# A change to a kernel

A Trainium2 kernel in raw Bass. Each change is traced through the code before it is run; then its result is given, and at the end why.

## The inputs

From the reference program:

~~~python
kernel_name = 'mk_seq_postln_d2_jaxref_r8_a54be9'
~~~

The reference program's inputs, by name, type and shape:

~~~text
L0_attn_x: float32 [2, 512, 512]
L0_attn_wq: float32 [512, 4096]
L0_attn_wk: float32 [512, 1024]
L0_attn_wv: float32 [512, 1024]
L0_attn_wo: float32 [4096, 512]
L0_ffn_W_gate: float32 [1376, 512]
L0_ffn_W_up: float32 [1376, 512]
L0_ffn_W_down: float32 [512, 1376]
L1_attn_Wq: float32 [512, 512]
L1_attn_Wk: float32 [512, 128]
L1_attn_Wv: float32 [512, 128]
L1_attn_Wo: float32 [512, 512]
L1_ffn_weight: float32 [512, 512]
L1_ffn_lora_A: float32 [8, 512, 16]
L1_ffn_lora_B: float32 [8, 16, 512]
L1_ffn_gw1: float32 [32, 512]
L1_ffn_gb1: float32 [32]
L1_ffn_ln_gamma: float32 [32]
L1_ffn_ln_beta: float32 [32]
L1_ffn_gw2: float32 [8, 32]
L1_ffn_gb2: float32 [8]
~~~

## The kernel

This version passes the check below. Parts that the changes do not touch are left out, as marked.

~~~python
from contextlib import ExitStack
import math
import numpy as np
import concourse.bass as bass
from concourse import mybir
from concourse.alu_op_type import AluOpType as ALU
F32 = mybir.dt.float32
F32R = mybir.dt.float32r
BF16 = mybir.dt.bfloat16
ACT = mybir.ActivationFunctionType
P = 128
BATCH, SEQ, D = 2, 512, 512
TOK = BATCH * SEQ
TILES = TOK // P
SEQ_TILES = SEQ // P
KC = D // P
# ... lines 17 to 34 left out
UNIT_PIECES = 5
# ... lines 36 to 51 left out
def aligned(at):
    return -(-at // 32) * 32
def weights_done(pair, kind, g, h=0):
# ... lines 55 to 65 left out
        mm = pe.matmul(out, a, b, start=(n == 0), stop=(n == len(steps) - 1))
# ... lines 67 to 76 left out
        self.xT_at = at
# ... lines 78 to 103 left out
def attention0(nc, t, x_T, weight_stream, x_rows, cos_T, sin_T, masks, ident_in, feed_weights, psum):
    ctx = ExitStack()
    with ctx:
        def sb(name, shape, dt=F32):
            return ctx.enter_context(nc.sbuf_tensor(name, shape, dt))
        sem = lambda name: ctx.enter_context(nc.semaphore(name))
# ... lines 110 to 112 left out
        wo_hi, wo_lo = (sb(f"wo_{n}", [P, 2, GROUP0, D], F32R) for n in ("hi", "lo"))
        first_out = nc.alloc_sbuf_tensor_at("first_out", [P, GROUP0, D], F32, offset=wo_at + 4 * GROUP0 * D)
        first_v = nc.alloc_sbuf_tensor_at("first_v", [P, 2, D], F32, offset=wo_at + 4 * 3 * GROUP0 * D)
        qT_hi, qT_lo = (sb(f"qT_{n}", [P, 2, GROUP0, SEQ], F32R) for n in ("hi", "lo"))
        kT_hi, kT_lo = (sb(f"kT_{n}", [P, 2, SEQ], F32R) for n in ("hi", "lo"))
        v_hi, v_lo = (sb(f"v_{n}", [P, TILES, 2 * P], F32R) for n in ("hi", "lo"))
# ... lines 119 to 121 left out
        wq_hi, wq_lo = (sb(f"wq_{n}", [P, GROUP0, KC, P], F32R) for n in ("hi", "lo"))
        assert aligned(nc.sbuf_base) >= feed.early_end
        wk_hi, wk_lo = (sb(f"wk_{n}", [P, KC, P], F32R) for n in ("hi", "lo"))
        wv_hi, wv_lo = (sb(f"wv_{n}", [P, KC, 2, P], F32R) for n in ("hi", "lo"))
# ... lines 126 to 128 left out
        pT_hi, pT_lo = (sb(f"pT_{n}", [P, 2, GROUP0 * P], F32R) for n in ("hi", "lo"))
        oT_at = aligned(nc.sbuf_base)
        oT_hi, oT_lo = (sb(f"oT_{n}", [P, 2, GROUP0 * P], F32R) for n in ("hi", "lo"))
# ... lines 132 to 134 left out
        turned = sb("turned", [P, 2, SEQ])
# ... lines 136 to 141 left out
        inv_sum = sb("inv_sum", [P, 2, GROUP0])
        gate = sb("gate", [P, 2])
        rows, ident = t["rows"], t["ident"]
        ps_s, ps_a, ps_t = psum[0:2], psum[2:4], psum[4:6]
        ps_o, ps_y = psum[6], psum[7]
# ... lines 147 to 155 left out
        turned_done, sin_done, cos_done = sem("turned_done"), sem("sin_done"), sem("cos_done")
        roped, rope_hi, rope_lo = sem("roped"), sem("rope_hi"), sem("rope_lo")
        v_ready, v_hi_done, v_lo_done = sem("v_ready"), sem("v_hi_done"), sem("v_lo_done")
        scored, masked, max_done = sem("scored"), sem("masked"), sem("max_done")
        exp_done, inv_done, probs_done = sem("exp_done"), sem("inv_done"), sem("probs_done")
        pT_ready, pT_hi_done, pT_lo_done = sem("pT_ready"), sem("pT_hi_done"), sem("pT_lo_done")
# ... lines 162 to 241 left out
        def _(act):
# ... lines 243 to 268 left out
            def rope_high(i, a, first=False):
                u, piece = divmod(a, UNIT_PIECES)
# ... lines 271 to 273 left out
            def high_values(i, tile):
                act.wait_ge(v_ready, TILES * i + tile + 1)
                act.activation(v_hi[:, tile % TILES, :], ps_t[1][:, 0:2 * P], ACT.Copy).then_inc(v_hi_done, 1)
            def exps(i, s):
                act.wait_ge(max_done, SLOTS * i + s + 1)
                width = key_tiles(s % 4)[1] * P
# ... lines 280 to 389 left out
        def _(pool):
# ... lines 391 to 417 left out
            def normalise(i, s):
                width = key_tiles(s % 4)[1] * P
# ... lines 420 to 431 left out
        def _(dve):
# ... lines 433 to 452 left out
            def rope_low(i, a, first=False):
                u, piece = divmod(a, UNIT_PIECES)
                hi = kT_hi[:, u % 2, :] if piece == 0 else qT_hi[:, u % 2, piece - 1, :]
                lo = kT_lo[:, u % 2, :] if piece == 0 else qT_lo[:, u % 2, piece - 1, :]
                dve.wait_ge(rope_hi, PAIR_PIECES * i + a + 1)
                dve.tensor_tensor(lo, turned_at(a, first), hi.bitcast(F32), ALU.subtract).then_inc(rope_lo, 1)
            def low_values(i, tile):
                dve.wait_ge(v_hi_done, TILES * i + tile + 1)
                dve.tensor_tensor(v_lo[:, tile % TILES, :], ps_t[1][:, 0:2 * P],
                                  v_hi[:, tile % TILES, :].bitcast(F32), ALU.subtract).then_inc(v_lo_done, 1)
            def mask_rows(i, s):
                width = key_tiles(s % 4)[1] * P
# ... lines 465 to 478 left out
            def normalise(i, s):
                invert(i, s)
                dve.wait_ge(inv_done, SLOTS * i + s + 1)
                width = key_tiles(s % 4)[1] * P
# ... lines 483 to 600 left out
        def _(pe):
            def project(i, a, steps=(0, 3 * KC), arriving=False):
                u, piece = divmod(a, UNIT_PIECES)
# ... lines 604 to 611 left out
                for n in range(*steps):
# ... lines 613 to 615 left out
                    mm = pe.matmul(ps_a[a % 2][:, :], w[hi][:, k, :], part[:, k, cols], start=(n == 0),
# ... lines 617 to 628 left out
            def scores(i, s):
# ... lines 630 to 633 left out
                for pair in range(2):
                    if s >= 1:
                        pe.wait_ge(masked, GROUP0 * (SLOTS * i + s - 1) + 2 * pair + 2)
                    for h in (2 * pair, 2 * pair + 1):
# ... lines 638 to 640 left out
                        for n, (q, k) in enumerate(steps):
                            mm = pe.matmul(ps_s[pair][:, (h % 2) * 2 * P:((h % 2) * 2 + count) * P], q[:, u % 2, h, at],
                                           k[:, u % 2, keys], start=(n == 0), stop=(n == 2))
                    mm.then_inc(scored, 1)
            def turn_probs(i, s, last):
                pe.wait_ge(probs_done, GROUP0 * (SLOTS * i + s + 1))
                for kb in range(key_tiles(s % 4)[1]):
# ... lines 648 to 650 left out
                    for h in range(GROUP0):
                        mm = pe.transpose(ps_t[kb][:, h * P:(h + 1) * P], probs[:, s % 2, h, kb * P:(kb + 1) * P],
# ... lines 653 to 674 left out
            def turn_x(n):
                for k in range(KC):
                    mm = pe.transpose(psum[4 + n][:, k * P:(k + 1) * P], rows[:, SEQ_TILES + n, k * P:(k + 1) * P], ident[:, :])
# ... lines 678 to 743 left out
def layout0(inputs):
# ... lines 745 to 750 left out
    def add(pair, n):
# ... lines 752 to 760 left out
    for pair in range(PAIRS):
# ... lines 762 to 775 left out
class Norm:
    def __init__(self, ctx, nc, name, rows, ident, eps, eps_set, transposed=True):
        sb = lambda n, shape: ctx.enter_context(nc.sbuf_tensor(f"{name}_{n}", shape, F32))
        sem = lambda n: ctx.enter_context(nc.semaphore(f"{name}_{n}"))
        self.rows, self.ident = rows, ident
# ... lines 781 to 786 left out
        self.sqrt_done, self.inv_done, self.normed = sem("sqrt_done"), sem("inv_done"), sem("normed")
        if transposed:
            self.turned, self.hi_done, self.lo_done = sem("turned"), sem("hi_done"), sem("lo_done")
# ... lines 790 to 807 left out
    def turn(self, pe, t):
# ... lines 809 to 811 left out
        for k in range(KC):
            mm = pe.transpose(self.banks[t % 2][:, k * P:(k + 1) * P], self.rows[:, t, k * P:(k + 1) * P], self.ident[:, :])
# ... lines 814 to 818 left out
        at = slice(t * P, (t + 1) * P)
# ... lines 820 to 824 left out
class Ahead:
    def __init__(self, nc, at, weights_at, banks, sems):
        def put(name, shape, at, dt=F32):
            return nc.alloc_sbuf_tensor_at("a1_" + name, shape, dt, offset=at)
        self.at, self.weights_at, self.banks = at, weights_at, banks
        self.xT = put("xT", [P, KC, 2, TOK], at, F32R)
        self.xT_hi, self.xT_lo = self.xT[:, :, 0, :], self.xT[:, :, 1, :]
        width = D + 2 * D // 4
        self.w_hi = put("w_hi", [P, KC, width], weights_at, F32R)
        self.w_lo = put("w_lo", [P, KC, width], weights_at + 4 * KC * width, F32R)
        self.raw_at = weights_at + 8 * KC * width
# ... lines 836 to 848 left out
def feed_forward0(nc, t, weight_stream, w_qkv, cos_in, sin_in, mask_in, psum):
    ctx = ExitStack()
    with ctx:
        sem = lambda name: ctx.enter_context(nc.semaphore(name))
# ... lines 853 to 949 left out
        def _(pe):
# ... lines 951 to 972 left out
            def down(tile, some, done=None):
                at = slice(tile * P, (tile + 1) * P)
                for f in some:
                    for h, w in ((hT_hi, wd_hi), (hT_hi, wd_lo), (hT_lo, wd_hi)):
                        mm = pe.matmul(ps_y[tile % 2][:, :], h[:, f, at], w[:, f, :], start=(f == 0 and h is hT_hi and w is wd_hi),
# ... lines 978 to 1000 left out
HEADS1, KV1 = 32, 8
HD1 = D // HEADS1
GROUP1 = HEADS1 // KV1
SCALE1 = HD1 ** -0.5
PARTS = 3
PAIR_ROWS = 2 * HD1
STACK = PARTS * PAIR_ROWS
UNITS1 = KV1 * BATCH
SLOTS1 = UNITS1 * GROUP1
KVW = 2 * KV1 * HD1
GROUP_COLS = GROUP1 * HD1
# ... lines 1012 to 1015 left out
PIECES = 3
TURNED_AT = {0: (0, 0), 1: (1, 0), 3: (1, 3 * P), 2: (2, 0)}
TURNED_WIDTH = (SEQ, SEQ, 2 * P)
# ... lines 1019 to 1029 stand in the diff
PARTS_AFTER = {0: [], 1: [0], 2: [1], 3: [2], 4: [3, 4], 5: [5], 6: [6]}
PART_BANKS = (4, 5, 4, 5, 4, 5, 4, 7, 7, 7)
# ... lines 1032 to 1041 left out
AHEAD = 6
def attention1(nc, t, w_o, w_f1, lora_b_in, small_in, result, psum):
    ctx = ExitStack()
    with ctx:
        def sb(name, shape, dt=F32):
            return ctx.enter_context(nc.sbuf_tensor("a1_" + name, shape, dt))
        sem = lambda name: ctx.enter_context(nc.semaphore("a1_" + name))
        rows, ident = t["rows"], t["ident"]
        def over(name, shape, at, dt=F32):
            return nc.alloc_sbuf_tensor_at("f1_" + name, shape, dt, offset=at)
        ahead = t["next"]
        xT_at = ahead.at
        xT, xT_hi, xT_lo, w_hi, w_lo = ahead.xT, ahead.xT_hi, ahead.xT_lo, ahead.w_hi, ahead.w_lo
        assert aligned(nc.sbuf_base) == xT_at
        sb("xT_place", [P, KC, 2, TOK])
        qT_hi, qT_lo = (sb(f"qT_{n}", [P, KC, TOK], F32R) for n in ("hi", "lo"))
        kT_at = aligned(nc.sbuf_base)
        kT_hi, kT_lo = (sb(f"kT_{n}", [P, TOK], F32R) for n in ("hi", "lo"))
        stack_at = aligned(nc.sbuf_base)
        q_stack = sb("q_stack", [P, 2, 2, SEQ], F32R)
        k_stack = sb("k_stack", [P, 2, 2, SEQ], F32R)
        assert aligned(nc.sbuf_base) == ahead.weights_at
        sb("w_place", [P, 2, KC, D + KVW])
        wo_hi, wo_lo = w_hi[:, :, 0:D], w_lo[:, :, 0:D]
# ... lines 1066 to 1098 stand in the diff
        h = sb("h", [P, TILES, GATE_H])
        hT = sb("hT", [P, 2, P])
        taken = [by_at]
        def over_by(name, shape, dt=F32):
            at = taken[0]
            taken[0] = aligned(at + 4 * math.prod(shape[1:]))
            return over(name, shape, at, dt)
# ... lines 1106 to 1119 left out
        names, at = {}, 0
        for name, width in SMALL.items():
            names[name] = small[:, at:at + width]
            at += width
        norm = t["norms"][1]
# ... lines 1125 to 1131 stand in the diff
        ps_gates = [psum[1][:, P:P + 4 * EXPERTS], psum[6][:, P:P + 4 * EXPERTS]]
        ps_count = psum[6][:, 2 * P:2 * P + 2 * EXPERTS]
        constants_in, weight_in, w_hi_done, w_lo_done = ahead.constants_in, ahead.weight_in, ahead.w_hi_done, ahead.w_lo_done
        pads_set = sem("pads_set")
# ... lines 1136 to 1150 stand in the diff
        side_hi_done, side_lo_done = sem("side_hi_done"), sem("side_lo_done")
        main_hi_done, main_lo_done = sem("main_hi_done"), sem("main_lo_done")
# ... lines 1153 to 1156 left out
        low_turned_done, low_hi_done, low_lo_done = sem("low_turned"), sem("low_hi_done"), sem("low_lo_done")
# ... lines 1158 to 1160 left out
        half = HD1 // 2
# ... lines 1162 to 1180 left out
        def _(sp):
# ... lines 1182 to 1184 left out
            def load_keys(u, version, arrived):
                b, g = divmod(u, KV1)
                for part, source in enumerate((kT_hi, kT_lo, kT_hi)):
                    to = part * PAIR_ROWS + version * HD1
                    sp.dma_start(k_stack[to:to + HD1, u % 2, version, :].bitcast(F32),
                                 source[g * HD1:(g + 1) * HD1, b * SEQ:(b + 1) * SEQ].bitcast(F32)).then_inc(arrived, 16)
            def load_queries(u, pair, arrived):
                b, g = divmod(u, KV1)
                first = (g % 2) * GROUP_COLS + pair * PAIR_ROWS
                for part, source in enumerate((qT_hi, qT_hi, qT_lo)):
                    sp.dma_start(q_stack[part * PAIR_ROWS:(part + 1) * PAIR_ROWS, u % 2, pair, :].bitcast(F32),
                                 source[first:first + PAIR_ROWS, g // 2, b * SEQ:(b + 1) * SEQ].bitcast(F32)).then_inc(arrived, 16)
# ... lines 1197 to 1203 left out
            sp.wait_ge(pads_set, 1)
            sp.wait_ge(part_lo, TURNS_OF[0])
            load_stacks(0)
            load_stacks(1)
            for u in range(2, UNITS1):
                if u == KV1:
                    sp.wait_ge(part_lo, TURNS_OF[1])
                sp.wait_ge(scored, PIECES * GROUP1 * (u - 1))
# ... lines 1212 to 1215 left out
                if u == KV1:
                    sp.wait_ge(w_lo_done, 3 * KC)
                    sp.dma_start(side_raw[:, :, :], w_f1.rearrange("k p c -> p k c")[:, :, D:]).then_inc(side_in, 16)
# ... lines 1219 to 1226 stand in the diff
            sp.wait_ge(stored, 16 * TILES)
        @block.scalar
        def _(act):
            norm.root(act, TILES - 1)
# ... lines 1231 to 1263 stand in the diff
                copy_values(tile)
                for j in PARTS_AFTER[tile]:
# ... lines 1266 to 1274 stand in the diff
                u, h = divmod(s, GROUP1)
# ... lines 1276 to 1289 stand in the diff
            def low_rows(tile):
                act.wait_ge(h_copied, tile + 1)
                act.activation(low[:, tile, :], ps_side[tile % 2][:, GATE_H:GATE_H + LORA], ACT.Copy).then_inc(low_copied, 1)
# ... lines 1293 to 1296 left out
            def turned_gates(part):
                act.wait_ge(gate_steps, 2 * part + 1)
                act.activation(hT[:, part, :], ps_hT[part], ACT.Relu).then_inc(hT_done, 1)
# ... lines 1300 to 1302 left out
                               scale=last.inv_deviation[:, tile:tile + 1]).then_inc(last.normed, 1)
            for tile in range(4):
# ... lines 1305 to 1313 stand in the diff
                    if tile == 2:
                        act.wait_ge(main_lo_done, KC)
# ... lines 1316 to 1335 left out
            for part in range(2):
                act.wait_ge(low_turned_done, part + 1)
                act.activation(low_T_hi[:, part * 512:(part + 1) * 512], ps_low[part][:, :], ACT.Copy).then_inc(low_hi_done, 1)
# ... lines 1339 to 1344 left out
        def _(pool):
            def out_weight(n):
                hi, lo, raw = out_half(n)
                pool.wait_ge(weight_in[n // 2], 32)
# ... lines 1349 to 1392 stand in the diff
                pool.tensor_copy(side_hi[:, k, :], side_raw[:, k, :]).then_inc(side_hi_done, 1)
# ... lines 1394 to 1411 stand in the diff
                    raise_diagonal(s - SIDE_SLOT - KC)
# ... lines 1413 to 1419 stand in the diff
        @block.vector
        def _(dve):
            ahead.add_row(dve, rows, norm, TILES - 1)
            norm.scale(dve, TILES - 1)
            dve.wait_ge(constants_in, 48)
            def rotate(tile):
                q_in = ps_q[tile][:, 0:D].rearrange("p (h d) -> p h d", d=HD1)
                k_in = ps_kv[tile][:, 0:KV1 * HD1].rearrange("p (h d) -> p h d", d=HD1)
                c, s_ = cos[:, tile % SEQ_TILES, :], sin[:, tile % SEQ_TILES, :]
# ... lines 1429 to 1431 left out
                for source, n, at in ((q_in, HEADS1, 0), (k_in, KV1, D)):
# ... lines 1433 to 1436 left out
                    for to, of in ((slice(0, half), slice(half, HD1)), (slice(half, HD1), slice(0, half))):
                        dve.tensor_tensor(out[:, :, to], source[:, :, of],
                                          s_[:, to].rearrange("p (a d) -> p a d", a=1).broadcast_to([P, n, half]),
                                          ALU.mult).then_inc(sin_done, 1)
            def low_part(j):
                dve.wait_ge(part_hi, j + 1)
                hi, lo, turned = part_tiles(j)
                dve.tensor_tensor(lo, turned, hi.bitcast(F32), ALU.subtract).then_inc(part_lo, 1)
            def maxima(s):
                if s >= GROUP1:
                    dve.wait_ge(pT_ready, PIECES * (s - GROUP1 + 1))
                for qt in ROW_TILES:
                    bank, at = SCORES_AT[qt]
                    seen = (qt + 1) * P
                    dve.wait_ge(scored, PIECES * s + bank + 1)
# ... lines 1452 to 1478 stand in the diff
                    norm.split_low(dve, TILES - 2 + tile)
                for j in PARTS_AFTER[tile]:
                    low_part(j)
# ... lines 1482 to 1498 stand in the diff
                instruction.then_inc(step_done, 1)
                dve.wait_ge(step_done, steps[0])
            def each_of(ap, n, width):
                return ap.rearrange("p (a c) -> p a c", a=1).broadcast_to([P, n, width])
            def each_column(ap, width, n):
                return ap.rearrange("p (t a) -> p t a", a=1).broadcast_to([P, n, width])
            def low_out(tile):
                at = slice(tile * P, (tile + 1) * P)
                dve.wait_ge(out_hi, tile + 1)
                dve.tensor_tensor(outT_lo[:, :, at], out_bank(tile), outT_hi[:, :, at].bitcast(F32),
                                  ALU.subtract).then_inc(out_lo, 1)
            def add_output(tile):
                dve.wait_ge(y_ready, tile + 1)
                dve.tensor_tensor(rows[:, tile, :], ps_y[tile % 2][:, :], rows[:, tile, :], ALU.add).then_inc(y_added, 1)
# ... lines 1513 to 1515 left out
            def shift_last(tile):
                one = slice(tile, tile + 1)
                dve.wait_ge(last.sqrt_done, tile + 1)
                dve.reciprocal(last.inv_deviation[:, one], last.deviation[:, one]).then_inc(last.inv_done, 1)
                dve.wait_ge(last.inv_done, tile + 1)
                dve.scalar_tensor_tensor(shift[:, one], last.mean_var[:, tile, 0:1], -1.0, last.inv_deviation[:, one],
                                         ALU.mult, ALU.mult).then_inc(shifted, 1)
            def gate_rows(tile):
                dve.wait_ge(side_ready, tile + 1)
                dve.tensor_tensor(h[:, tile, :], ps_side[tile % 2][:, 0:GATE_H], names["gb1"], ALU.add).then_inc(h_copied, 1)
# ... lines 1526 to 1528 left out
            def gate_scale(tile):
# ... lines 1530 to 1534 left out
                dve.tensor_tensor(h[:, tile, :], h[:, tile, :], names["beta"], ALU.add).then_inc(h_done, 1)
            def choose(part):
                tiles = range(4 * part, 4 * part + 4)
                some = slice(4 * part, 4 * part + 4)
                dve.wait_ge(gate_steps, 2 * part + 2)
# ... lines 1540 to 1547 left out
                step(dve.tensor_copy(top_at[:, some, :], top_index[:, some, :]))
                dve.tensor_tensor(gap[:, some], top[:, some, 1], top[:, some, 0], ALU.subtract).then_inc(choice_done, 1)
                for n in range(2):
                    found = dve.tensor_tensor(chosen[:, n, some, :], each_column(top_at[:, some, n], EXPERTS, 4),
                                              each_of(names["index"], 4, EXPERTS), ALU.is_equal)
                step(found)
                dve.tensor_reduce(count[:, part, :, :].rearrange("p n e -> p (n e)"),
# ... lines 1555 to 1561 stand in the diff
            for tile in range(TILES):
                add_output(tile)
# ... lines 1564 to 1599 left out
            for part in range(2):
                some = slice(4 * part, 4 * part + 4)
# ... lines 1602 to 1618 left out
        def _(pe):
            def turn_part(j):
# ... lines 1621 to 1627 left out
                if j == 7:
                    pe.wait_ge(sin_done, 4 * TILES)
                elif j >= 8:
                    pe.wait_ge(part_lo, j)
                elif j >= 2:
                    pe.wait_ge(part_lo, j - 1)
                for k, piece in enumerate(pieces):
                    mm = pe.transpose(ps_part[j][:, k * P:(k + 1) * P], piece, ident[:, :])
                mm.then_inc(part_ready, 1)
            def scores(s):
# ... lines 1638 to 1644 left out
                for piece, tiles in enumerate(((3,), (2, 0), (1,))):
                    if s >= 1:
                        pe.wait_ge(max_done, SEQ_TILES * (s - 1) + maxima_before(tiles[-1]))
                    for n, qt in enumerate(tiles):
                        at = SCORES_AT[qt][1]
                        mm = pe.matmul(ps_s[piece][:, at:at + (qt + 1) * P],
                                       q_stack[0:STACK, u % 2, h // 2, qt * P:(qt + 1) * P],
                                       k_stack[0:STACK, u % 2, h % 2, 0:(qt + 1) * P], start=True, stop=True,
                                       skip_group_check=True)
                    mm.then_inc(scored, 1)
            def turn(s):
                pe.wait_ge(exp_done, SEQ_TILES * (s + 1))
# ... lines 1657 to 1699 stand in the diff
                at = slice(tile * P, (tile + 1) * P)
                pe.wait_ge(norm.lo_done, tile + 1)
# ... lines 1702 to 1708 left out
                three(pe, ps_kv[tile][:, 0:KVW], [(xT_hi[:, k, at], xT_lo[:, k, at], w_hi[:, k, D:], w_lo[:, k, D:])
# ... lines 1710 to 1712 left out
                if tile == 2:
                    pe.wait_ge(ahead.y_added, TILES)
                for j in PARTS_AFTER.get(tile, []):
                    turn_part(j)
                if tile == TILES - 2:
                    pe.wait_ge(v_done, TILES - 2)
# ... lines 1719 to 1739 stand in the diff
                    mm = pe.transpose(ps_out[tile % 2][:, k * P:(k + 1) * P], o_tok[:, tile, k * P:(k + 1) * P],
                                      ident[:, :])
                mm.then_inc(out_turned, 1)
            def project_out(tile):
# ... lines 1744 to 1746 left out
                at = slice(tile * P, (tile + 1) * P)
# ... lines 1748 to 1756 left out
            def main(tile):
                at = slice(tile * P, (tile + 1) * P)
                for k in range(KC):
                    for a, b in ((xT_hi, main_hi), (xT_hi, main_lo), (xT_lo, main_hi)):
                        pe.matmul(ps_main[tile % AHEAD][:, :], a[:, k, at], b[:, k, :],
                                  start=(k == 0 and a is xT_hi and b is main_hi), stop=False)
            def turn_gates(part):
                pe.wait_ge(h_done, 4 * part + 4)
                pe.transpose(ps_hT[part], h[:, 4 * part:4 * part + 4, :].rearrange("p t c -> p (t c)"),
                             ident[:, :]).then_inc(gate_steps, 1)
            def gate(part):
                pe.wait_ge(hT_done, part + 1)
                pe.matmul(ps_gates[part], hT[:, part, :], names["gw2"], start=True, stop=True).then_inc(gate_steps, 1)
            def low_rank(tile):
                at = slice(tile * P, (tile + 1) * P)
                for a, b in ((low_T_hi, b_hi), (low_T_hi, b_lo), (low_T_lo, b_hi)):
                    mm = pe.matmul(ps_main[tile % AHEAD][:, :], a[:, at], b[:, :], start=False, stop=(a is low_T_lo))
                mm.then_inc(sum_ready, 1)
# ... lines 1775 to 1786 stand in the diff
                    norm2.turn(pe, tile - 2)
                if tile == 3:
# ... lines 1789 to 1805 left out
            main(4)
            pe.wait_ge(low_copied, TILES - 1)
# ... lines 1808 to 1814 stand in the diff
                               start=(part == 0), stop=(part == 1))
            mm.then_inc(counted, 1)
            main(1)
            pe.wait_ge(low_copied, TILES)
            for part in range(2):
                pe.wait_ge(weighted, part + 1)
                for j in range(4):
                    mm = pe.transpose(ps_low[part][:, j * P:(j + 1) * P], low[:, 4 * part + j, :], ident[:, :])
                mm.then_inc(low_turned_done, 1)
# ... lines 1824 to 1855 left out
def program(nc, a, out):
    with ExitStack() as ctx:
        rows = ctx.enter_context(nc.sbuf_tensor("rows", [P, TILES, D], F32))
        ident = ctx.enter_context(nc.sbuf_tensor("identity", [P, P], F32))
        psum = [ctx.enter_context(nc.psum_tensor(f"bank{n}", [P, 512], F32)) for n in range(8)]
# ... lines 1861 to 1865 left out
        sem = lambda name: ctx.enter_context(nc.semaphore(name))
# ... lines 1867 to 1886 left out
~~~

## The check

Each version is built for the chip and then run in the instruction-level simulator with its race detector on. The run must end, and the outputs must be finite and agree with the reference within bounds. A version can fail by a data race, a semaphore race, a deadlock, NaN or inf, wrong values, a read of memory that it has not written, or a refusal by the build. The simulator fills memory that was never written with NaN and refuses most reads of bytes that still belong to an earlier tile.

## Change 1, to the kernel above

~~~diff
--- before.py
+++ after.py
@@ -1019,11 +1019,12 @@
 KEY_TILES = (0, 1, 3, 2)
 HEAD_PROBS = 2 * SEQ + 2 * P
 STACK_DMAS = 16 * (2 * PARTS + 2 * PARTS)
-HALF = P // 2
-ONE_AT = 2 * HD1
-PAIRS1 = 2 * UNITS1
+RING = 6
+VALUE_COLS = HD1 + 2
+HEAD_ROWS = P // GROUP1
+APPLY_KEYS = ((0, 3), (1, 2))
 SIDE_SLOT = 44
-AHEAD_SCORES, AHEAD_MAXIMA, AHEAD_EXPS, BEHIND_APPLY = 3, 2, 1, 1
+AHEAD_SCORES, AHEAD_MAXIMA, AHEAD_EXPS = 3, 2, 1
 CONSTANTS = 3
 TURNS = [("q", 0), ("q", 1), ("q", 2), ("q", 3), ("k", 0), ("q", 4), ("q", 5), ("q", 6), ("q", 7), ("k", 1)]
 TURNS_OF = {0: 5, 1: 10}
@@ -1066,33 +1067,34 @@
         staged_at = aligned(nc.sbuf_base)
         assert staged_at == ahead.raw_at
         staged = sb("staged", [P, 2, D + KVW])
-        v_now = sb("v_now", [P, 2, SEQ_TILES, 3 * HALF], F32R)
+        free_at = aligned(nc.sbuf_base)
+        assert free_at + 4 * 3 * D <= ahead.raw_at + 4 * KC * (D + KVW)
         cos, sin, mask = ahead.cos, ahead.sin, ahead.mask
         sb("tables_place", [P, (ahead.end - aligned(nc.sbuf_base)) // 4])
         q_tok = sb("q_tok", [P, TILES, D])
         k_tok_at = aligned(nc.sbuf_base)
         k_tok = sb("k_tok", [P, TILES, KV1 * HD1])
-        v_tok = sb("v_tok", [P, UNITS1, SEQ_TILES, HD1])
+        v_flat = sb("v_tok", [P, UNITS1 * SEQ_TILES * VALUE_COLS + HEAD_ROWS])
+        v_tok = v_flat[:, 0:UNITS1 * SEQ_TILES * VALUE_COLS].rearrange("p (u t c) -> p u t c", u=UNITS1, t=SEQ_TILES)
         o_tok = q_tok
         probs = sb("probs", [P, GROUP1, HEAD_PROBS])
-        flat, pT_size = xT[:, :, :, :].rearrange("p k h c -> p (k h c)"), 2 * PIECES * SEQ
-        pT_hi, pT_lo = (flat[:, n * pT_size:(n + 1) * pT_size].rearrange("p (n a c) -> p n a c", n=2, a=PIECES)
-                        for n in range(2))
-        pT_raw_at = aligned(nc.sbuf_base)
-        pT_raw = sb("pT_raw", [P, 2, SEQ])
+        pT = over("pT", [P, RING, HEAD_PROBS], xT_at)
+        b_at = aligned(nc.sbuf_base)
+        sb("b_place", [P, 2, D])
         oT_now = sb("oT_now", [P, SEQ])
-        o_sum = sb("o_sum", [P, SEQ_TILES, 2, HD1])
         by_at = aligned(nc.sbuf_base)
         by_cos, by_sin = sb("by_cos", [P, D + KV1 * HD1]), sb("by_sin", [P, D + KV1 * HD1])
         neg_max = sb("neg_max", [P, GROUP1, SEQ_TILES])
-        inv_sum = sb("inv_sum", [P, SEQ_TILES, 2])
+        inv_sum = sb("inv_sum", [P, SEQ_TILES, GROUP1])
         outT_hi, outT_lo = qT_hi, qT_lo
         side_hi, side_lo = w_hi[:, :, D:], w_lo[:, :, D:]
         side_raw = over("side_raw", [P, KC, SIDE], staged_at)
         b_raw = over("b_raw", [P, D], staged_at + 4 * KC * SIDE)
-        main_raw = [over(f"main_raw{n}", [P, 2, D], xT_at + 4 * (2 * pT_size + n * 2 * D)) for n in range(2)]
+        main_first = over("main_first", [P, 1, D], xT_at + 4 * RING * HEAD_PROBS)
+        main_rest = over("main_rest", [P, KC - 1, D], free_at)
+        main_raw = [main_first[:, 0, :]] + [main_rest[:, k, :] for k in range(KC - 1)]
         main_hi, main_lo = (over(f"main_{n}", [P, KC, D], stack_at + 4 * KC * D * i, F32R) for i, n in enumerate(("hi", "lo")))
-        b_hi, b_lo = (over(f"b_{n}", [P, D], pT_raw_at + 4 * D * i, F32R) for i, n in enumerate(("hi", "lo")))
+        b_hi, b_lo = (over(f"b_{n}", [P, D], b_at + 4 * D * i, F32R) for i, n in enumerate(("hi", "lo")))
         low_T_hi, low_T_lo = (over(f"low_T_{n}", [P, TOK], k_tok_at + 4 * TOK * i, F32R) for i, n in enumerate(("hi", "lo")))
         small = sb("small", [P, sum(SMALL.values())])
         low = sb("low", [P, TILES, LORA])
@@ -1125,7 +1127,7 @@
         norm2 = t["norms"][2].attach(psum[4:6], xT_hi, xT_lo)
         last = t["norms"][3]
         ps_q, ps_kv, ps_part = [psum[n] for n in Q_BANKS], [psum[n] for n in KV_BANKS], [psum[n] for n in PART_BANKS]
-        ps_s, ps_t, ps_o, ps_turn = psum[0:3], psum[3:6], psum[6], psum[7]
+        ps_s, ps_t, ps_o = psum[0:3], psum[3:6], psum[6:8]
         ps_out, ps_y, ps_side = psum[0:2], psum[2:4], psum[6:8]
         ps_main, ps_low = psum[0:6], psum[6:8]
         ps_hT = [psum[1][:, 0:P], psum[6][:, 0:P]]
@@ -1136,15 +1138,12 @@
         qkv_ready, sin_done, v_done = sem("qkv_ready"), sem("sin_done"), sem("v_done")
         tok_done = sem("tok_done")
         part_ready, part_hi, part_lo = sem("part_ready"), sem("part_hi"), sem("part_lo")
-        v_hi_done, v_lo_done = sem("v_hi_done"), sem("v_lo_done")
         first_stack_in = sem("first_stack_in")
         stack_in = [sem(f"stack_in{n}") for n in range(2)]
         scored, max_done, exp_done = sem("scored"), sem("max_done"), sem("exp_done")
-        pT_ready, pT_copied = sem("pT_ready"), sem("pT_copied")
-        pT_hi_done, pT_hi_pool = sem("pT_hi_done"), sem("pT_hi_pool")
-        pT_lo_dve, pT_lo_pool = sem("pT_lo_dve"), sem("pT_lo_pool")
+        pT_ready, pT_dve, pT_act = sem("pT_ready"), sem("pT_dve"), sem("pT_act")
         applied, o_read, o_turned = sem("applied"), sem("o_read"), sem("o_turned")
-        inv_done, low_read, summed, finished = sem("inv_done"), sem("low_read"), sem("summed"), sem("finished")
+        inv_done, finished = sem("inv_done"), sem("finished")
         out_turned, out_hi, out_lo = sem("out_turned"), sem("out_hi"), sem("out_lo")
         y_ready, y_added = sem("y_ready"), sem("y_added")
         side_in, main_in = sem("side_in"), sem("main_in")
@@ -1219,8 +1218,8 @@
                     sp.dma_start(b_raw[:, :], lora_b_in).then_inc(side_in, 16)
                 if u == KV1 + 1:
                     sp.dma_start(small[:, :], small_in).then_inc(main_in, 16)
-                    for n in range(2):
-                        sp.dma_start(main_raw[n][:, :, :], w_f1[2 * n:2 * n + 2].rearrange("k p c -> p k c")[:, :, 0:D]).then_inc(main_in, 16)
+                    for place, some in ((main_first, slice(0, 1)), (main_rest, slice(1, KC))):
+                        sp.dma_start(place[:, :, :], w_f1[some].rearrange("k p c -> p k c")[:, :, 0:D]).then_inc(main_in, 16)
             for tile in range(TILES):
                 sp.wait_ge(last.normed, tile + 1)
                 sp.dma_start(result[tile * P:(tile + 1) * P, :], rows[:, tile, :]).then_inc(stored, 16)
@@ -1231,33 +1230,26 @@
             def copy_values(tile):
                 b, at = divmod(tile, SEQ_TILES)
                 act.wait_ge(sin_done, 4 * (tile + 1))
-                act.activation(v_tok[:, b * KV1:(b + 1) * KV1, at, :],
+                act.activation(v_tok[:, b * KV1:(b + 1) * KV1, at, 0:HD1],
                                ps_kv[tile][:, KV1 * HD1:KVW].rearrange("p (g d) -> p g d", d=HD1),
                                ACT.Copy).then_inc(v_done, 1)
             def high_part(j):
                 act.wait_ge(part_ready, j + 1)
                 hi, _, turned = part_tiles(j)
                 act.activation(hi, turned, ACT.Copy).then_inc(part_hi, 1)
-            def high_values(u):
-                if u >= 2:
-                    act.wait_ge(applied, GROUP1 * (u - 1))
-                act.activation(v_now[:, u % 2, :, HALF:HALF + HD1], v_tok[:, u, :, :],
-                               ACT.Copy).then_inc(v_hi_done, 1)
             def exps(s):
                 h = s % GROUP1
                 for qt in ROW_TILES:
                     act.wait_ge(max_done, SEQ_TILES * s + maxima_before(qt))
                     act.activation(row_probs(s, qt), row_probs(s, qt), ACT.Exp, bias=neg_max[:, h, qt:qt + 1],
                                    scale=-1.0).then_inc(exp_done, 1)
-            def high_turned(s):
-                if s >= 2:
-                    act.wait_ge(applied, s - 1)
-                act.wait_ge(pT_ready, PIECES * s + 1)
-                act.activation(pT_raw[:, s % 2, :], ps_t[0][:, :], ACT.Copy).then_inc(pT_copied, 1)
+            def copy_turned(s):
+                if s >= RING:
+                    act.wait_ge(applied, 2 * ((s - RING) // GROUP1 + 1))
                 for piece in (1, 2):
-                    width = TURNED_WIDTH[piece]
+                    width, at = TURNED_WIDTH[piece], piece * SEQ
                     act.wait_ge(pT_ready, PIECES * s + piece + 1)
-                    act.activation(pT_hi[:, s % 2, piece, 0:width], ps_t[piece][:, 0:width], ACT.Copy).then_inc(pT_hi_done, 1)
+                    act.activation(pT[:, s % RING, at:at + width], ps_t[piece][:, 0:width], ACT.Copy).then_inc(pT_act, 1)
             for tile in range(TILES - 1):
                 if tile < 2:
                     norm.high(act, TILES - 2 + tile)
@@ -1266,9 +1258,6 @@
                     high_part(j)
                 if tile == SEQ_TILES + 1:
                     act.wait_ge(v_done, SEQ_TILES)
-                    act.wait_ge(pads_set, 3)
-                    high_values(0)
-                    high_values(1)
                 if tile == TILES - 2:
                     exps(0)
             for s in range(SLOTS1 + 2):
@@ -1276,14 +1265,12 @@
                 if s + AHEAD_EXPS < SLOTS1:
                     exps(s + AHEAD_EXPS)
                 if s < SLOTS1:
-                    high_turned(s)
+                    copy_turned(s)
                 if s == 0:
                     copy_values(TILES - 1)
                     act.wait_ge(v_done, TILES)
                 if s in PARTS_IN_LOOP:
                     high_part(PARTS_IN_LOOP[s])
-                if h == 2 and 2 <= u + 1 < UNITS1:
-                    high_values(u + 1)
             def high_out(tile):
                 act.wait_ge(out_turned, tile + 1)
                 act.activation(outT_hi[:, :, tile * P:(tile + 1) * P], out_bank(tile), ACT.Copy).then_inc(out_hi, 1)
@@ -1305,9 +1292,8 @@
                 high_out(tile)
             act.wait_ge(main_raised, KC)
             for k in range(KC):
-                act.activation(main_hi[:, k, :], main_raw[k // 2][:, k % 2, :], ACT.Copy).then_inc(main_hi_done, 1)
+                act.activation(main_hi[:, k, :], main_raw[k], ACT.Copy).then_inc(main_hi_done, 1)
             act.wait_ge(side_in, 32)
-            act.wait_ge(pT_lo_pool, SLOTS1)
             act.activation(b_hi[:, :], b_raw[:, :], ACT.Copy).then_inc(main_hi_done, 1)
             for tile in range(TILES):
                 if tile >= 2:
@@ -1349,44 +1335,17 @@
                 pool.tensor_copy(hi, raw).then_inc(w_hi_done, 1)
                 pool.wait_ge(w_hi_done, KC + n + 1)
                 pool.tensor_tensor(lo, raw, hi.bitcast(F32), ALU.subtract).then_inc(w_lo_done, 1)
-            def low_values(u):
-                pool.wait_ge(v_hi_done, u + 1)
-                at = v_now[:, u % 2, :, HALF:HALF + 2 * HD1]
-                pool.tensor_tensor(at[:, :, HD1:2 * HD1], v_tok[:, u, :, :], at[:, :, 0:HD1].bitcast(F32),
-                                   ALU.subtract).then_inc(v_lo_done, 1)
             pool.memset(k_stack[:, :, :, :].bitcast(F32), 0.0).then_inc(pads_set, 1)
-            pool.memset(v_now[:, :, :, :].bitcast(F32), 0.0).then_inc(pads_set, 1)
-            pool.wait_ge(pads_set, 2)
-            pool.memset(v_now[:, :, :, HALF + ONE_AT:HALF + ONE_AT + 1].bitcast(F32), 1.0).then_inc(pads_set, 1)
+            pool.memset(v_flat[:, :], 1.0).then_inc(pads_set, 1)
             def turn_rows(tile):
                 pool.wait_ge(sin_done, 4 * (tile + 1))
                 pool.tensor_tensor(q_tok[:, tile, :], by_cos[:, 0:D], by_sin[:, 0:D], ALU.add).then_inc(tok_done, 1)
                 pool.tensor_tensor(k_tok[:, tile, :], by_cos[:, D:], by_sin[:, D:], ALU.add).then_inc(tok_done, 1)
             for tile in range(TILES - 1):
                 turn_rows(tile)
-                if tile == SEQ_TILES + 1:
-                    low_values(0)
-                    low_values(1)
-            def low_turned(s):
-                if s >= 2:
-                    pool.wait_ge(applied, s - 1)
-                pool.wait_ge(pT_copied, s + 1)
-                pool.tensor_copy(pT_hi[:, s % 2, 0, :], pT_raw[:, s % 2, :]).then_inc(pT_hi_pool, 1)
-                pool.wait_ge(pT_hi_pool, s + 1)
-                pool.tensor_tensor(pT_lo[:, s % 2, 0, :], pT_raw[:, s % 2, :], pT_hi[:, s % 2, 0, :].bitcast(F32),
-                                   ALU.subtract).then_inc(pT_lo_pool, 1)
-            def finish(n):
-                u, pair = divmod(n, 2)
-                b, g = divmod(u, KV1)
-                at = g * GROUP_COLS + pair * PAIR_ROWS
-                pool.wait_ge(summed, n + 1)
-                pool.tensor_tensor(o_tok[:, b * SEQ_TILES:(b + 1) * SEQ_TILES, at:at + PAIR_ROWS].rearrange(
-                    "p t (h d) -> p t h d", d=HD1), o_sum[:, :, :, :],
-                                   inv_sum[:, :, :].rearrange("p t (h a) -> p t h a", a=1).broadcast_to(
-                                       [P, SEQ_TILES, 2, HD1]), ALU.mult).then_inc(finished, 1)
             def raise_diagonal(k):
                 pool.wait_ge(main_in, 48)
-                diagonal = main_raw[k // 2][:, k % 2, k * P:(k + 1) * P]
+                diagonal = main_raw[k][:, k * P:(k + 1) * P]
                 pool.tensor_tensor(diagonal, diagonal, ident[:, :], ALU.add).then_inc(main_raised, 1)
             def side_weight(k):
                 pool.wait_ge(side_in, 32)
@@ -1394,18 +1353,11 @@
                 pool.wait_ge(side_hi_done, k + 1)
                 pool.tensor_tensor(side_lo[:, k, :], side_raw[:, k, :], side_hi[:, k, :].bitcast(F32),
                                    ALU.subtract).then_inc(side_lo_done, 1)
-            for s in range(SLOTS1 + 2):
-                u, h = divmod(s, GROUP1)
-                if s < SLOTS1:
-                    low_turned(s)
-                if s == 0:
-                    turn_rows(TILES - 1)
+            turn_rows(TILES - 1)
+            for s in range(2, SLOTS1):
+                pool.wait_ge(pT_dve, s)
                 if s in OUT_SLOTS:
                     out_weight(OUT_SLOTS.index(s))
-                if s % 2 == 1 and s >= 3:
-                    finish((s - 3) // 2)
-                if h == 2 and 2 <= u + 1 < UNITS1:
-                    low_values(u + 1)
                 if SIDE_SLOT <= s < SIDE_SLOT + KC:
                     side_weight(s - SIDE_SLOT)
                 if SIDE_SLOT + KC <= s < SIDE_SLOT + 2 * KC:
@@ -1413,7 +1365,7 @@
             pool.memset(ones[:, :], 1.0).then_inc(pads_set, 1)
             for k in range(KC):
                 pool.wait_ge(main_hi_done, k + 1)
-                pool.tensor_tensor(main_lo[:, k, :], main_raw[k // 2][:, k % 2, :], main_hi[:, k, :].bitcast(F32),
+                pool.tensor_tensor(main_lo[:, k, :], main_raw[k], main_hi[:, k, :].bitcast(F32),
                                    ALU.subtract).then_inc(main_lo_done, 1)
             pool.wait_ge(main_hi_done, KC + 1)
             pool.tensor_tensor(b_lo[:, :], b_raw[:, :], b_hi[:, :].bitcast(F32), ALU.subtract).then_inc(main_lo_done, 1)
@@ -1452,27 +1404,28 @@
                     dve.tensor_tensor_reduce(row_probs(s, qt), ps_s[bank][:, at:at + seen], mask[:, SEQ - seen:SEQ],
                                              -SCALE1, HIGHEST, ALU.add, ALU.min,
                                              neg_max[:, s % GROUP1, qt:qt + 1]).then_inc(max_done, 1)
-            def low_turned(s):
-                for piece in (1, 2):
-                    width = TURNED_WIDTH[piece]
-                    dve.wait_ge(pT_hi_done, 2 * s + piece)
-                    dve.tensor_tensor(pT_lo[:, s % 2, piece, 0:width], ps_t[piece][:, 0:width],
-                                      pT_hi[:, s % 2, piece, 0:width].bitcast(F32), ALU.subtract).then_inc(pT_lo_dve, 1)
+            def copy_turned(s):
+                if s >= RING:
+                    dve.wait_ge(applied, 2 * ((s - RING) // GROUP1 + 1))
+                dve.wait_ge(pT_ready, PIECES * s + 1)
+                dve.tensor_copy(pT[:, s % RING, 0:SEQ], ps_t[0][:, :]).then_inc(pT_dve, 1)
             def evacuate(n):
                 dve.wait_ge(applied, 2 * (n + 1))
                 if n >= 1:
                     dve.wait_ge(o_turned, n)
-                dve.tensor_copy(oT_now[:, :], ps_o[:, :]).then_inc(o_read, 1)
+                dve.tensor_copy(oT_now[:, :], ps_o[n % 2][:, :]).then_inc(o_read, 1)
             def join(n):
-                turned = ps_turn[:, :].rearrange("p (t h d) -> p t h d", t=SEQ_TILES, h=2)
+                b, g = divmod(n, KV1)
+                turned = ps_o[n % 2][:, :].rearrange("p (t h d) -> p t h d", t=SEQ_TILES, h=GROUP1)
                 dve.wait_ge(o_turned, n + 1)
                 if n >= 1:
                     dve.wait_ge(finished, n)
-                dve.reciprocal(inv_sum[:, :, :], turned[:, :, :, ONE_AT]).then_inc(inv_done, 1)
-                dve.tensor_copy(o_sum[:, :, :, :], turned[:, :, :, HD1:2 * HD1]).then_inc(low_read, 1)
-                dve.wait_ge(low_read, n + 1)
+                dve.reciprocal(inv_sum[:, :, :], turned[:, :, :, HD1]).then_inc(inv_done, 1)
                 dve.wait_ge(inv_done, n + 1)
-                dve.tensor_tensor(o_sum[:, :, :, :], turned[:, :, :, 0:HD1], o_sum[:, :, :, :], ALU.add).then_inc(summed, 1)
+                dve.tensor_tensor(o_tok[:, b * SEQ_TILES:(b + 1) * SEQ_TILES, g * GROUP_COLS:(g + 1) * GROUP_COLS].rearrange(
+                    "p t (h d) -> p t h d", d=HD1), turned[:, :, :, 0:HD1],
+                                  inv_sum[:, :, :].rearrange("p t (h a) -> p t h a", a=1).broadcast_to(
+                                      [P, SEQ_TILES, GROUP1, HD1]), ALU.mult).then_inc(finished, 1)
             for tile in range(TILES - 1):
                 rotate(tile)
                 if tile < 2:
@@ -1482,17 +1435,17 @@
             maxima(0)
             maxima(1)
             rotate(TILES - 1)
-            for s in range(SLOTS1 + 2):
-                if s % 2 == 1 and s >= 3:
-                    evacuate((s - 3) // 2)
+            for s in range(SLOTS1 + 3):
+                if s % GROUP1 == 2 and s >= GROUP1:
+                    evacuate(s // GROUP1 - 1)
                 if s + AHEAD_MAXIMA < SLOTS1:
                     maxima(s + AHEAD_MAXIMA)
                 if s < SLOTS1:
-                    low_turned(s)
+                    copy_turned(s)
                 if s in PARTS_IN_LOOP:
                     low_part(PARTS_IN_LOOP[s])
-                if s % 2 == 1 and 3 <= s < SLOTS1 + 1:
-                    join((s - 3) // 2)
+                if s % GROUP1 == 3 and GROUP1 <= s < SLOTS1:
+                    join(s // GROUP1 - 1)
             steps = [0]
             def step(instruction):
                 steps[0] += 1
@@ -1555,7 +1508,7 @@
                                   chosen[:, :, some, :].rearrange("p n t e -> p n e t"), mybir.AxisListType.X,
                                   ALU.add).then_inc(choice_done, 1)
             low_out(0)
-            join(PAIRS1 - 1)
+            join(UNITS1 - 1)
             for tile in range(1, 4):
                 low_out(tile)
             dve.wait_ge(main_in, 48)
@@ -1657,43 +1610,43 @@
                 for piece, tiles in enumerate(((0,), (1, 3), (2,))):
                     if s >= 1:
                         if piece == 0:
-                            pe.wait_ge(pT_copied, s)
+                            pe.wait_ge(pT_dve, s)
                         else:
-                            pe.wait_ge(pT_lo_dve, 2 * (s - 1) + piece)
+                            pe.wait_ge(pT_act, 2 * (s - 1) + piece)
                     for kb in tiles:
                         for qt in range(kb, SEQ_TILES):
                             at = TURNED_AT[kb][1] + (qt - kb) * P
                             mm = pe.transpose(ps_t[piece][:, at:at + P], row_probs(s, qt)[:, kb * P:(kb + 1) * P], ident[:, :])
                     mm.then_inc(pT_ready, 1)
-            def apply(s):
-                u, h = divmod(s, GROUP1)
-                if s == 0:
+            def apply(u, part):
+                if u == 0 and part == 0:
                     pe.wait_ge(v_done, TILES)
-                if h == 0:
-                    pe.wait_ge(v_lo_done, u + 1)
-                if h % 2 == 0 and s >= 2:
-                    pe.wait_ge(o_read, s // 2)
-                pe.wait_ge(pT_lo_pool, s + 1)
-                pe.wait_ge(pT_lo_dve, 2 * (s + 1))
-                window = HALF - (h % 2) * HALF
-                for kb in KEY_TILES:
+                    pe.wait_ge(pads_set, 2)
+                    pe.wait_ge(sin_done, 4 * TILES)
+                if u == 1 and part == 0:
+                    pe.wait_ge(part_lo, len(TURNS))
+                if u >= 2 and part == 0:
+                    pe.wait_ge(finished, u - 1)
+                if part == 0:
+                    pe.wait_ge(pT_dve, GROUP1 * (u + 1))
+                    pe.wait_ge(pT_act, 2 * GROUP1 * (u + 1))
+                for kb in APPLY_KEYS[part]:
                     piece, at = TURNED_AT[kb]
-                    width = SEQ - kb * P
-                    for part in (pT_hi, pT_lo):
-                        mm = pe.matmul(ps_o[:, kb * P:SEQ], v_now[:, u % 2, kb, window:window + P],
-                                       part[:, s % 2, piece, at:at + width],
-                                       start=(h % 2 == 0 and kb == 0 and part is pT_hi),
-                                       stop=(h % 2 == 1 and kb == KEY_TILES[-1] and part is pT_lo),
-                                       skip_group_check=True)
+                    at += piece * SEQ
+                    value = (u * SEQ_TILES + kb) * VALUE_COLS
+                    for h in range(GROUP1):
+                        mm = pe.matmul(ps_o[u % 2][h * HEAD_ROWS:(h + 1) * HEAD_ROWS, kb * P:SEQ],
+                                       v_flat[:, value:value + HEAD_ROWS],
+                                       pT[:, (GROUP1 * u + h) % RING, at:at + SEQ - kb * P],
+                                       start=(kb == APPLY_KEYS[0][0]), stop=(kb == APPLY_KEYS[-1][-1]),
+                                       skip_group_check=True, tile_position=(0, h * HEAD_ROWS))
                 mm.then_inc(applied, 1)
             def turn_output(n):
                 pe.wait_ge(o_read, n + 1)
-                if n >= 1:
-                    pe.wait_ge(summed, n)
-                else:
+                if n == 0:
                     pe.wait_ge(part_lo, len(TURNS))
                 for j in range(SEQ_TILES):
-                    mm = pe.transpose(ps_turn[:, j * P:(j + 1) * P], oT_now[:, j * P:(j + 1) * P], ident[:, :])
+                    mm = pe.transpose(ps_o[n % 2][:, j * P:(j + 1) * P], oT_now[:, j * P:(j + 1) * P], ident[:, :])
                 mm.then_inc(o_turned, 1)
             pe.wait_ge(w_lo_done, KC)
             for tile in range(TILES):
@@ -1719,21 +1672,21 @@
                     pe.wait_ge(norm.lo_done, TILES)
                     scores(0)
             pe.wait_ge(part_lo, PARTS_AFTER[TILES - 2][0] + 1)
-            for s in range(SLOTS1 + 1):
+            for s in range(SLOTS1 + 2):
                 if s < SLOTS1:
                     turn(s)
-                if BEHIND_APPLY <= s < SLOTS1 + BEHIND_APPLY:
-                    apply(s - BEHIND_APPLY)
+                if s >= GROUP1 and s % GROUP1 < 2:
+                    apply(s // GROUP1 - 1, s % GROUP1)
                 if s == 0:
                     scores(2)
-                if s % 2 == 1 and s >= 3:
-                    turn_output((s - 3) // 2)
+                if s % GROUP1 == 3 and s >= GROUP1:
+                    turn_output(s // GROUP1 - 1)
                 if s + AHEAD_SCORES < SLOTS1:
                     scores(s + AHEAD_SCORES)
                 if s in PARTS_IN_LOOP:
                     turn_part(PARTS_IN_LOOP[s])
             def turn_out(tile):
-                pe.wait_ge(finished, PAIRS1 * (tile // SEQ_TILES + 1) // BATCH)
+                pe.wait_ge(finished, UNITS1 * (tile // SEQ_TILES + 1) // BATCH)
                 if tile >= 2:
                     pe.wait_ge(out_lo, tile - 1)
                 for k in range(KC):
@@ -1775,12 +1728,12 @@
             pe.wait_ge(max_done, SEQ_TILES * SLOTS1)
             turn_out(0)
             turn_out(1)
-            turn_output(PAIRS1 - 1)
+            turn_output(UNITS1 - 1)
             turn_out(2)
             turn_out(3)
             pe.wait_ge(w_lo_done, 3 * KC)
-            pe.wait_ge(pT_copied, SLOTS1)
-            pe.wait_ge(pT_lo_dve, 2 * SLOTS1)
+            pe.wait_ge(pT_dve, SLOTS1)
+            pe.wait_ge(pT_act, 2 * SLOTS1)
             for tile in range(TILES):
                 project_out(tile)
                 if tile >= 2:
@@ -1808,7 +1761,7 @@
             turn_gates(1)
             gate(1)
             main(5)
-            pe.wait_ge(pads_set, 4)
+            pe.wait_ge(pads_set, 3)
             pe.wait_ge(choice_done, 4)
             for part in range(2):
                 mm = pe.matmul(ps_count, ones[:, :], count[:, part, :, :].rearrange("p n e -> p (n e)"),
~~~

### Trace

1. Hunks in order.
- Constants: `RING = 6`, `VALUE_COLS = 18`, `HEAD_ROWS = 32`, `APPLY_KEYS`.
- SBUF: `v_now`, `pT_hi/lo`, `pT_raw` and `o_sum` go. `v_flat`, a plain-F32 `pT` ring over xT, `b_place`, `main_first` and `main_rest` come.
- PSUM: `ps_o` becomes banks 6 and 7.
- Semaphores: `pT_dve` and `pT_act` replace the copy and split ones; `finished` moves to DVE.
- SP: two main-weight loads, still three `main_in` increments.
- Act: `copy_values` writes 16 of 18 columns, `high_values` goes, `copy_turned` comes, the `pads_set` wait goes.
- Pool: `memset(v_flat, 1.0)`; the low-part and finish work goes; the loop starts at 2 and waits `pT_dve`.
- DVE: `copy_turned`, new `evacuate` and `join`, range 67.
- PE: `apply(u, part)` in four column tiles, new `turn_output`; later waits use the new names and `pads_set` 3.

2. Space. `free_at` is raw_at + 4·2·768 = raw_at + 6144. `main_rest` takes 4·3·512 = 6144 and ends at 12288, equal to 4·4·768, so the assert holds. `pT` is 6·1280 = 7680 elements, `main_first` 512 more, which is 8192 = KC·2·TOK. `tables_place` pads to `ahead.end`, so dropping `v_now` frees nothing after it. Later growth is 640 − 512 + 32 = 160 bytes, small.

3. Does `v_flat[:, value:value + 32]` run out? The largest value is 63·18 = 1134, ending at 1166, and the width is 1152 + 32 = 1184. Columns past 18 belong to the next key tile or the pad of ones, and feed output rows 18 to 31 of a head, which `join` ignores. Only column 16 serves as the sum, and it keeps 1.0.

4. Is the column tiling legal? Outputs start at partitions 0, 32, 64 and 96, matching `tile_position=(0, h * HEAD_ROWS)`; K is 128, M is 32 and N at most 512 fp32. The Trainium skill's PSUM page says start clears bits over the bank in the quadrants written, so each head's kb = 0 start leaves the other heads alone. kb = 0 covers all 512 columns; kb 3, 1, 2 accumulate. Ring columns: kb 3 at 896:1024, kb 1 at 512:896, kb 2 at 1024:1280, as `copy_turned` places them.

5. Does the ring wrap too early? s = 6 overwrites slot 0 and waits `applied` 2; PE issues `apply(0,0)` at s = 4 and `apply(0,1)` at s = 5, before it needs slot 6 copied. s = 10 overwrites slot 4 of unit 1 and waits for 4, supplied at PE s = 9. s = 63 overwrites 57, unit 14, and waits 30, supplied at s = 61. No cycle appears.

6. Output chain. `evacuate(0)` at DVE s = 6 waits `applied` 2; `turn_output(0)` at PE s = 7 waits `o_read` 1; `join(0)` at DVE s = 7 waits `o_turned` 1. `apply(2,0)` at s = 12 waits `finished` 1, so bank 6 is free. At the end, `apply(15,0)` and `(15,1)` run at s = 64 and 65, `evacuate(15)` at 66 within range 67, and `join(15)` and `turn_output(15)` come after the loops. `turn_out(0)` waits 8, `turn_out(4)` waits 16. The counts agree.

7. Bank 7 is shared with parts 7 to 9. `apply(1,0)` waits `part_lo` 10 before touching it. Bank 6 waits on `v_done` 8 and `sin_done` 32. Overwriting q_tok through `o_tok` is protected, since `turn_output(0)` also waits `part_lo` 10.

8. Overlays. The first `pT` write follows `pT_ready`, raised by PE after all projections have read xT. `main_first` covers xT_lo of k = 3, tokens 512 and up; norm2's Act writes come behind `main_lo_done` KC at tile 2. `b_hi` has its own place, so its removed `pT_lo_pool` wait is not missed. Pool's `pT_dve` 2 at s = 2 implies the QKV reads of w are over. OUT_SLOTS is left out; whether it names slot 0 or 1 cannot be seen.

9. New initialisation: what orders Pool's `pool.memset(v_flat[:, :], 1.0)` against Act's writes into the same bytes? Before, v_tok was never memset; the pads lived in `v_now`, and Act waited `pads_set` 3 before writing that. Now the memset covers columns 0:16 of every value tile too, which `copy_values` fills. Act's path to `copy_values(0)` is `norm.root`, `norm.high(act, 6)`, then `act.wait_ge(sin_done, 4)`. No `pads_set` wait stands there.

10. Could the order be transitive? `sin_done` 4 comes from DVE's `rotate(0)`. The DVE lines before it wait `constants_in` 48 and do norm work. Its matmul inputs come from PE, which waits `w_lo_done` KC and `norm.lo_done` 1. Those first KC increments precede Pool's work here, since `out_weight` begins at w_hi_done KC + n + 1. They therefore come before the memset and order nothing after it. The first increment behind the memset other than `pads_set` is `tok_done` in `turn_rows(0)`, and that itself waits for `sin_done` 4. So `sin_done` 4 cannot depend on it without a deadlock in the passing code.

11. The remaining link would be a `pads_set` wait on PE or DVE before tile 0. Three lines of `rotate` and some in the PE projection are left out, but the diff changes none of them. A wait there for 2 would have meant a pad memset that this stage did not need. Readers printed are SP for 1 and PE's `apply` for 2. That PE wait orders memset before reads, not memset before Act's writes.

12. For later tiles, the single `by_cos` buffer suggests that rotate(1) waits on `tok_done`, but that line is unseen. It would cover tile 1 onward only. Tile 0 writes v_tok[:, 0:8, 0, 0:16] with no edge from the memset. The Trainium skill's overview says engines run in parallel unless a semaphore stands between them. That Pool would probably be done by then (3232 elements against a full projection) is timing, not order.

13. Weighing. Arithmetic, ring, banks and final counts hold. The fault met first is the unordered pair of writes to v_flat by Pool and by Act's `copy_values(0)`. A detector that follows semaphores should report it in the first tile, even though values would likely come out right. The unseen lines are the remaining doubt. The forecast is a data race.

Verdict before the run: it fails with a data race (chance of passing: 24 in 100).

### Result

The version failed with a data race.

~~~text
RaceCondition: Single-core race (core 0)
WRITE(a1_v_tok) without proper synchronization with prior op WRITE(a1_v_tok) which is Pool instruction #294, but this WRITE is only synchronized with Pool instructions through #292.
Prior Instruction I-7610 :  PL Memset out=[dt.float32@a1_v_tok_set:[[1184, 128], [1, 1184]]] mode=Const constant=1065353216  update:S[a1_pads_set]++1
Current Instruction I-6612 : ACT Activation wait:S[a1_sin_done]>=4 out=[dt.float32@a1_v_tok_set:[[1184, 128], [72, 8], [1, 16]]] in=[dt.float32@bank6_set+128:[[512, 128], [1, 128]], 0, 1, 0] func=ActivationFunctionType.Copy  update:S[a1_v_done]++1
~~~

## Trying a fix

Step 9 found it: Pool #294 is the 1184-wide Memset of `v_flat`, and the Act write waiting `sin_done` 4 is `copy_values(0)`, covered only through Pool #292. Act needs `pads_set` 2, waited for before its first write into `v_tok`.

~~~diff
--- before.py
+++ after.py
@@ -1231,4 +1231,5 @@
                 b, at = divmod(tile, SEQ_TILES)
                 act.wait_ge(sin_done, 4 * (tile + 1))
+                act.wait_ge(pads_set, 2)
                 act.activation(v_tok[:, b * KV1:(b + 1) * KV1, at, 0:HD1],
                                ps_kv[tile][:, KV1 * HD1:KVW].rearrange("p (g d) -> p g d", d=HD1),
~~~

The wait puts both Pool memsets before every `copy_values` write. Pool issues them before its first wait on `sin_done` in the printed code, so no cycle arises, and the third increment comes only after the slot loop. Ring, banks and final counts were recounted without a fault. What remains is a second fault in the attention loop that the early race hid, or an `OUT_SLOTS` entry below 2; passing is likelier. Chance of passing: 82 in 100.

The patched version passed the check.

The run confirms that no reported fault remained once Act waited for `pads_set` 2; the patched version was not run on a chip. The patch cures the fault and keeps all of the change. It repeats the wait in each `copy_values` call. One before the first call would do, and the repeats add no order. The forecast's `OUT_SLOTS` risk rested on a left-out line, and the pass shows no deadlock from it.

## Why change 1 failed

The deciding rule comes from the message, and the Trainium skill's overview agrees: engines run in parallel unless a semaphore stands between them, and unsynchronised access to the same memory is a real hazard. Before the change the pads lay in `v_now`, Act waited for `pads_set` 3 before filling it, and no memset touched `v_tok`.

A chip is exposed too: a late memset would replace values with 1.0, and no later write restores them.

The trace in hindsight. The forecast of a data race was right. Steps 9 and 10 decided it and hold.

Step 11 is false twice. "Three lines of `rotate`" are said to be left out, but two blocks of three and four lines are, seven in all. "Readers printed are SP for 1 and PE's `apply` for 2" omits the printed `pe.wait_ge(pads_set, 3)`, which comes far too late to matter.

Steps 10 to 12 leaned on left-out lines. The message settles the doubt about a hidden wait before tile 0. The `tok_done` link for later tiles stays a guess.

To carry over. When padding moves into a buffer that another engine also fills, and the memset covers the filled columns too, check that the filling engine's first write is ordered after the memset, by its own wait or through another engine's semaphores. A wait on the reading engine does not order the two writes.
